# A change to a kernel

A Trainium2 kernel in Tile for eight cores. Each change is traced through the code before it is run; then its result is given, and at the end why.

## The inputs

From the reference program:

~~~python
kernel_name = 'mk_decoder_postln_d1_seqx_r4_1c386c'
~~~

The reference program's inputs, by name, type and shape, before any split over the cores:

~~~text
x: bfloat16 [16, 256, 256]
ctx_1024: bfloat16 [16, 256, 256]
L0_attn_Wq: bfloat16 [256, 256]
L0_attn_bq: bfloat16 [256]
L0_attn_Wk: bfloat16 [256, 256]
L0_attn_bk: bfloat16 [256]
L0_attn_Wv: bfloat16 [256, 256]
L0_attn_bv: bfloat16 [256]
L0_attn_Wo: bfloat16 [256, 256]
L0_attn_bo: bfloat16 [256]
L0_attn_pos_bias: bfloat16 [16, 1023]
L0_xattn_igate_kernel: bfloat16 [768, 4]
L0_xattn_igate_bias: bfloat16 [4]
L0_xattn_fgate_kernel: bfloat16 [768, 4]
L0_xattn_fgate_bias: bfloat16 [4]
L0_xattn_outnorm_scale: bfloat16 [256]
L0_ffn_w_gate: bfloat16 [1024, 256]
L0_ffn_w_up: bfloat16 [1024, 256]
L0_ffn_w_down: bfloat16 [256, 1024]
~~~

## The kernel

This version passes the check below.

~~~python
import numpy as np
from concourse import bass, mybir
AF = mybir.ActivationFunctionType
OP = mybir.AluOpType
AX = mybir.AxisListType
BF = mybir.dt.bfloat16
F16 = mybir.dt.float16
F32 = mybir.dt.float32
U16 = mybir.dt.uint16
CORES = ("core_a", "core_b", "hbm")
MAGIC = 1536.0
SHIFT = 50.0
def input_shard_spec():
    return {"x": (CORES, None, None), "ctx_1024": (CORES, None, None), "L0_ffn_w_gate": (CORES, None), "L0_ffn_w_up": (CORES, None),
            "L0_ffn_w_down": (None, CORES)}
class Lazy:
    def __init__(self, tile, ref, chain=()):
        self.tile, self.ref, self.chain = tile, ref, chain
    def __getitem__(self, k):
        return Lazy(self.tile, self.ref[k], self.chain + (("__getitem__", (k,), {}),))
    def _call(self, m, *a, **k):
        return Lazy(self.tile, getattr(self.ref, m)(*a, **k), self.chain + ((m, a, k),))
    def rearrange(self, *a, **k):
        return self._call("rearrange", *a, **k)
    def unsqueeze(self, *a, **k):
        return self._call("unsqueeze", *a, **k)
    def to_broadcast(self, *a, **k):
        return self._call("to_broadcast", *a, **k)
    def bitcast(self, *a, **k):
        return self._call("bitcast", *a, **k)
    @property
    def shape(self):
        return self.ref.shape
    @property
    def dtype(self):
        return self.ref.dtype
    def real(self):
        v = self.tile.real()
        for m, a, k in self.chain:
            v = getattr(v, m)(*a, **k)
        return v
class LazyTile:
    def __init__(self, pool, shape, dtype, tag, bufs, psum):
        self.args = (pool, shape, dtype, tag, bufs)
        self.slot = (id(pool), tag, bufs)
        self.psum = psum
        self.t = None
    def real(self):
        if self.t is None:
            pool, shape, dtype, tag, bufs = self.args
            self.t = pool.tile(shape, dtype, tag=tag, name=tag, bufs=bufs)
        return self.t
def region(ap):
    ref = ap.ref if isinstance(ap, Lazy) else ap
    key = id(ap.tile) if isinstance(ap, Lazy) else ref.tensor.name
    pat = [list(p) for p in ref.ap]
    pitch, n = pat[0]
    p0, f0 = divmod(ref.offset, pitch)
    offs = np.zeros(1, dtype=np.int64) + f0
    for st, cnt in pat[1:]:
        if st != 0:
            offs = (offs[:, None] + st * np.arange(cnt)[None, :]).ravel()
    size = 1
    for st, cnt in pat[1:]:
        size *= cnt
    return key, p0, p0 + n, np.unique(offs), size
class Op:
    __slots__ = ("alts", "preds", "succs", "tiles", "prio", "grp", "npred", "ready", "key", "tab", "eng", "st", "en", "pick", "one", "lag")
def is_ap(a):
    return isinstance(a, Lazy) or (hasattr(a, "ap") and hasattr(a, "tensor"))
class Recorder:
    LAT = {"PE": 0.2, "ACT": 0.2, "DVE": 0.11, "POOL": 0.11}
    def __init__(self, engines):
        self.real = engines
        self.ops = []
        self.writes, self.reads = {}, {}
        self.grp = ""
        self.avail = {}
        self.stream, self.stream_pe = 0, {}
    def proxy(self, name):
        rec = self
        class P:
            def __getattr__(self, m):
                return lambda *a, **k: rec.record([(name, m, a, k)])
        return P()
    def cost(self, eng, m, a, k):
        if callable(m):
            return 0.0
        out = a[0] if a else k["out"]
        aps = [x for x in list(a) + list(k.values()) if is_ap(x)]
        size = 1
        for d in out.shape[1:]:
            size *= d
        naps = sum(1 for x in aps[1:] if tuple(x.shape[1:]) == (1,))
        if eng == "PE":
            if m == "transpose":
                return 0.02 + 128 * 0.00055
            n = 1
            for d in k["rhs"].shape[1:]:
                n *= d
            if k["lhsT"].shape[0] <= 32:
                return 0.05 + n * 0.00030
            return 0.02 + n * 0.00055
        if eng == "ACT":
            return 0.05 + size * 0.00090 + 0.09 * naps
        two = all(x.dtype in (BF, F16, U16) for x in aps if tuple(x.shape[1:]) != (1,))
        ps = any(isinstance(x, Lazy) and x.tile.psum for x in aps)
        if eng == "DVE":
            if m == "reciprocal":
                return 0.06 + size * 0.0065
            n = size
            if m in ("tensor_reduce", "bn_stats"):
                n = 1
                for d in aps[1].shape[1:]:
                    n *= d
            if m in ("tensor_copy", "tensor_scalar") and two and n > 32:
                return 0.065 + n * (0.00052 if ps else 0.00026)
            if m == "tensor_tensor_scan":
                return 0.06 + n * 0.002
            return 0.065 + n * 0.00105 + (0.06 if naps and size > 1 else 0.0)
        if k.get("op") == OP.pow or k.get("op1") == OP.pow:
            return 0.35 + 0.16 * size
        if m == "affine_select":
            return 0.1 + size * 0.0011
        return 0.05 + size * (0.0024 if m == "tensor_tensor" else 0.0012)
    def record(self, alts):
        outs, rds = [], []
        for eng, m, a, k in alts:
            out = a[0] if a else k["out"]
            aps = [x for x in list(a) + list(k.values()) if is_ap(x) and x is not out]
            outs.append(out)
            rds += aps
        out = outs[0]
        regs = [region(out)] + [region(x) for x in rds]
        key = regs[0][0]
        eng, m, a, k = alts[0]
        op = None
        if eng == "PE" and self.ops and self.ops[-1].eng == "PE" and self.ops[-1].eng == "PE" and self.ops[-1].key == key:
            op = self.ops[-1]
            e, c, items = op.alts[0]
            op.alts[0] = (e, c + self.cost(*alts[0]), items + [alts[0]])
        else:
            op = Op()
            op.alts, op.pick = [(x[0], self.cost(*x), [x]) for x in alts], 0
            op.preds, op.succs, op.tiles, op.grp = set(), [], set(), self.grp
            op.ready, op.tab, op.key, op.lag = 0.0, None, key, 0.0
            op.eng = eng if len(alts) == 1 else "*"
            op.one = op.eng
            self.ops.append(op)
            if eng == "PE":
                prev = self.stream_pe.get(self.stream)
                if prev is not None:
                    op.preds.add(prev)
                self.stream_pe[self.stream] = op
        if eng == "ACT" and m == "activation" and len(alts) == 1:
            op.tab = "ln" if a[2] in (AF.Exp, AF.Ln) else "silu" if a[2] == AF.Silu else None
        for x in [out] + rds:
            if isinstance(x, Lazy):
                op.tiles.add(x.tile)
        for i, (key, p0, p1, offs, _) in enumerate(regs):
            op.ready = max(op.ready, self.avail.get(key, 0.0))
            hits = self.writes.get(key, ())
            if i == 0:
                hits = list(hits) + list(self.reads.get(key, ()))
            for o2, q0, q1, of2 in hits:
                if o2 is op or o2 in op.preds:
                    continue
                if (eng == "PE" and o2.one == "PE" and i == 0) or (
                        p0 < q1 and q0 < p1 and np.intersect1d(offs, of2, assume_unique=True).size):
                    op.preds.add(o2)
        for i, (key, p0, p1, offs, _) in enumerate(regs):
            (self.writes if i == 0 else self.reads).setdefault(key, []).append((op, p0, p1, offs))
        return op
    def call(self, eng, fn, out, src, cost, lag):
        op = self.record([(eng, fn, (out, src), {})])
        op.alts = [(eng, cost, op.alts[0][2])]
        op.lag = lag
        return op
    def restart(self):
        self.ops, self.writes, self.reads, self.avail, self.stream_pe = [], {}, {}, {}, {}
    def emit(self, order):
        rl = lambda x: x.real() if isinstance(x, Lazy) else x
        for o in order:
            for eng, m, a, k in o.alts[o.pick][2]:
                if callable(m):
                    m()
                    continue
                getattr(self.real[eng], m)(*[rl(x) for x in a], **{n: rl(x) for n, x in k.items()})
def schedule(ops, boost, lat, toll):
    for o in ops:
        o.succs = []
        o.npred = len(o.preds)
    for o in ops:
        for t in o.tiles:
            t.left, t.end, t.held = 0, 0.0, False
    for o in ops:
        for p in o.preds:
            p.succs.append(o)
        for t in o.tiles:
            t.left += 1
    for o in reversed(ops):
        c, e = min((c, e) for e, c, _ in o.alts)
        o.prio = c + o.lag + max((s.prio + (lat[e] if s.one != e else 0.06) for s in o.succs), default=0.0)
    free = {e: 0.0 for e in lat}
    slots, order, table, now = {}, [], "ln", 0.0
    rdy = {o: o.ready for o in ops}
    live = [o for o in ops if o.npred == 0]
    while live:
        nxt, best = 1e9, None
        for o in live:
            st = rdy[o]
            for t in o.tiles:
                if not t.held:
                    q = slots.setdefault(t.slot, [0.0] * t.slot[2])
                    if not q:
                        st = None
                        break
                    st = max(st, min(q))
            if st is None:
                continue
            if st > now:
                nxt = min(nxt, st)
                continue
            fin, pick = min((max(now, free[e]) + c + (toll.get(e, 0.0) if len(o.alts) > 1 else 0.0), i) for i, (e, c, _) in enumerate(o.alts))
            e = o.alts[pick][0]
            if free[e] > now:
                nxt = min(nxt, free[e])
                continue
            pr = o.prio + boost.get(o.grp, 0.0) - (12.0 if o.tab and o.tab != table else 0.0)
            if best is None or pr > best[0]:
                best = (pr, o, pick)
        if best is None:
            assert nxt < 1e9, "no slot can be freed"
            now = nxt
            continue
        pr, o, pick = best
        e, c, _ = o.alts[pick]
        for t in o.tiles:
            if not t.held:
                q = slots[t.slot]
                q.remove(min(q))
                t.held = True
        if o.tab and o.tab != table:
            c += 1.3
            table = o.tab
        o.pick, o.st, o.en = pick, now, now + c
        free[e] = o.en
        live.remove(o)
        order.append(o)
        for t in o.tiles:
            t.left -= 1
            t.end = max(t.end, o.en + lat[e])
            if t.left == 0:
                slots[t.slot].append(t.end)
        for s in o.succs:
            s.npred -= 1
            rdy[s] = max(rdy[s], o.en + o.lag + (lat[e] if s.one != e else 0.0 if e == "PE" else 0.13))
            if s.npred == 0:
                live.append(s)
    assert len(order) == len(ops)
    return order
def kernel(tc, ins, outs):
    nc = tc.nc
    SP = nc.sync
    rec = Recorder({"DVE": nc.vector, "ACT": nc.scalar, "POOL": nc.gpsimd, "PE": nc.tensor})
    V, S, G, T = (rec.proxy(e) for e in ("DVE", "ACT", "POOL", "PE"))
    out = outs[0]
    from contextlib import ExitStack
    es = ExitStack()
    with es:
        cst = es.enter_context(tc.sbuf_pool(name="cst", bufs=1))
        wkp = es.enter_context(tc.sbuf_pool(name="wk", bufs=2))
        ps = es.enter_context(tc.psum_pool(name="ps", bufs=2))
        def lazy(pool, shape, dtype, tag, bufs, psum):
            n = 1
            for d in shape[1:]:
                n *= d
            ref = every[0][:shape[0], :, :].rearrange("p r f -> p (r f)").bitcast(dtype)[:, :n]
            if len(shape) == 3:
                ref = ref.rearrange("p (a b) -> p a b", b=shape[2])
            return Lazy(LazyTile(pool, shape, dtype, tag, bufs, psum), ref)
        class Work:
            shared = {"P": 5, "sb": 2, "u": 3, "th": 4, "hq": 4, "hT": 4}
            count, made = {}, {}
            def tile(self, shape, dtype, name, tag=None, bufs=None):
                if tag in self.shared:
                    return lazy(wkp, shape, dtype, tag, self.shared[tag], False)
                n = self.count[name] = self.count.get(name, 0) + 1
                if (name, n) not in self.made:
                    self.made[name, n] = cst.tile(shape, dtype, name=f"{name}_{n}")
                return self.made[name, n]
        wk = sm = Work()
        def big():
            return lazy(ps, [128, 1024], F32, "big", 2, True)
        def acc(dt=F32):
            return lazy(ps, [128, 512 if dt == F32 else 1024], dt, "acc", 3, True)
        def obank():
            return lazy(ps, [128, 512], F32, "ob", 1, True)
        yo = cst.tile([128, 4, 256], BF, name="yo")
        every = [cst.tile([128, 8, 256], BF, name=f"every{t}") for t in range(4)]
        wsum = cst.tile([128, 8, 3], F32, name="wsum")
        wall = cst.tile([128, 8, 768], BF, name="wall")
        oks = cst.tile([128, 8, 1], F32, name="oks")
        again = cst.tile([128, 8, 1024], BF, name="again")
        cc = es.enter_context(tc.collective(replica_groups=[list(range(8))],
                                            shared_outs=[e[:] for e in every] + [wsum[:], wall[:], oks[:], again[:]], sems=8))
        xt = cst.tile([128, 4, 256], BF, name="xt")
        SP.dma_start(out=xt[:], in_=ins["x"][:, :, :].rearrange("b (t p) d -> p (b t) d", p=128))
        wn = {}
        wrow = {}
        def load_w(n, e):
            w = cst.tile([128, 2, 256], BF, name="n" + n)
            e.dma_start(out=w[:], in_=ins["L0_attn_" + n][:, :].rearrange("(o p) i -> p o i", p=128))
            wn[n] = w
        def load_row(n, e):
            r = cst.tile([1, 256], BF, name="r" + n)
            e.dma_start(out=r[:], in_=ins["L0_attn_" + n][:].rearrange("(o d) -> o d", o=1))
            wrow[n] = r
        load_w("Wq", nc.scalar)
        load_w("Wk", SP)
        bqk = cst.tile([4, 128], BF, name="bqk")
        nc.scalar.dma_start(out=bqk[0:2, :], in_=ins["L0_attn_bq"][:].rearrange("(o d) -> o d", o=2))
        SP.dma_start(out=bqk[2:4, :], in_=ins["L0_attn_bk"][:].rearrange("(o d) -> o d", o=2))
        nc.scalar.preload_act_table_set("natural_log_exp_and_others")
        load_w("Wv", nc.scalar)
        hank = [cst.tile([128, 4, 384], BF, name=f"hank{g}") for g in range(4)]
        pb = ins["L0_attn_pos_bias"][:, :]
        def load_hank(g):
            src = bass.AP(pb.tensor, pb.offset + g * 4 * 1023, [[1, 128], [1023, 4], [1, 384]])
            SP.dma_start(out=hank[g][:], in_=src)
        load_row("bv", SP)
        load_hank(0)
        load_hank(1)
        load_hank(2)
        cx = cst.tile([128, 4, 256], BF, name="cx")
        SP.dma_start(out=cx[:], in_=ins["ctx_1024"][:, :, :].rearrange("b (t p) d -> p (b t) d", p=128))
        load_hank(3)
        wsh = cst.tile([128, 3, 256], BF, name="wsh")
        for k, n in enumerate(("w_gate", "w_up")):
            SP.dma_start(out=wsh[:, k, :], in_=ins["L0_ffn_" + n][:, :])
        SP.dma_start(out=wsh[:, 2, :].rearrange("p (o i) -> p o i", o=2), in_=ins["L0_ffn_w_down"][:, :].rearrange("(o p) i -> p o i", p=128))
        load_w("Wo", SP)
        load_row("bo", SP)
        gk = cst.tile([128, 6, 2, 4], BF, name="gk")
        gbr = cst.tile([1, 8], BF, name="gbr")
        for k, n in enumerate(("igate", "fgate")):
            SP.dma_start(out=gk[:, :, k, :], in_=ins[f"L0_xattn_{n}_kernel"][:, :].rearrange("(c p) h -> p c h", p=128))
            SP.dma_start(out=gbr[:, k * 4:(k + 1) * 4], in_=ins[f"L0_xattn_{n}_bias"][:].rearrange("(o h) -> o h", o=1))
        osr = cst.tile([1, 256], BF, name="osr")
        SP.dma_start(out=osr[:], in_=ins["L0_xattn_outnorm_scale"][:].rearrange("(o d) -> o d", o=1))
        arrive = [(xt, 2.9), (wn["Wq"], 3.3), (wn["Wk"], 3.7), (bqk, 4.6), (wn["Wv"], 5.0), (wrow["bv"], 5.5), (hank[0], 6.2), (hank[1], 7.4),
                  (hank[2], 8.6), (cx, 9.4), (hank[3], 10.6), (wsh, 12.0), (wn["Wo"], 12.6), (wrow["bo"], 12.7), (gk, 14.0), (gbr, 14.0),
                  (osr, 14.5),]
        for k, v in arrive:
            rec.avail[k[:].tensor.name] = v
        def band(t, op, fill, base, pat, cm, init=0.0):
            G.memset(t, init)
            G.affine_select(out=t, in_=t, compare_op=op, fill=fill, base=base, pattern=pat, channel_multiplier=cm)
        ident = cst.tile([128, 128], BF, name="ident")
        band(ident[:], OP.not_equal, 1.0, 0, [[-1, 128]], 1)
        hmask = cst.tile([128, 2], F32, name="hmask")
        idv = ident[:, :].rearrange("p (a e c) -> p a e c", e=2, c=16)
        for e in range(2):
            V.tensor_reduce(hmask[:, e:e + 1], idv[:, :, e, :], axis=AX.XY, op=OP.add)
        shift = cst.tile([128, 1], F32, name="shift")
        V.memset(shift[:], -SHIFT)
        magic = cst.tile([128, 1], F32, name="magic")
        V.memset(magic[:], MAGIC)
        mmagic = cst.tile([128, 1], F32, name="mmagic")
        V.memset(mmagic[:], -MAGIC)
        ones = cst.tile([1, 128], BF, name="ones")
        V.memset(ones[:], 1.0)
        Va = cst.tile([128, 4, 16, 17], BF, name="Va")
        V.memset(Va[:, :, :, 16:17], 1.0)
        Ca = cst.tile([128, 4, 4, 65], BF, name="Ca")
        mhalf = cst.tile([128, 8], F32, name="mhalf")
        onesf = cst.tile([128, 128], F32, name="onesf")
        onesb = cst.tile([128, 1], BF, name="onesb")
        identh = cst.tile([128, 128], F16, name="identh")
        identf = cst.tile([128, 128], F32, name="identf")
        cmask = cst.tile([128, 128], BF, name="cmask")
        triu = cst.tile([128, 128], F32, name="triu")
        selp = cst.tile([4, 4, 128], BF, name="selp")
        cen = cst.tile([128, 128], BF, name="cen")
        def late_consts():
            G.memset(Ca[:, :, :, 64:65], 1.0)
            G.memset(mhalf[:], -0.5)
            G.memset(onesf[:], 1.0)
            G.memset(onesb[:], 1.0)
            G.tensor_copy(identh[:], ident[:])
            G.tensor_copy(identf[:], ident[:])
            band(cmask[:], OP.is_ge, 1e30, 0, [[1, 128]], -1)
            band(triu[:], OP.is_ge, 0.0, 0, [[1, 128]], -1, init=1.0)
            band(selp[:], OP.not_equal, 1.0, 0, [[-1, 4], [0, 128]], 1)
            G.memset(cen[:], 0.0)
            for k in range(2):
                G.memset(cen[k * 64:(k + 1) * 64, k * 64:(k + 1) * 64], -1.0 / 64)
            G.tensor_tensor(cen[:], cen[:], ident[:], op=OP.add)
        def copy(dst, src):
            rec.record([("DVE", "tensor_copy", (dst, src), {}), ("ACT", "copy", (dst, src), {})])
        def affine(dst, src, scale, bias, engines=("DVE", "ACT")):
            alts = []
            for e in engines:
                if e == "ACT":
                    alts.append((e, "activation", (dst, src, AF.Identity), dict(scale=scale, bias=bias)))
                else:
                    alts.append((e, "tensor_scalar", (dst, src, scale, bias), dict(op0=OP.mult, op1=OP.add)))
            rec.record(alts)
        def transpose4(src_blocks, dst):
            t = acc(BF)
            n = len(src_blocks)
            for i, sblk in enumerate(src_blocks):
                T.transpose(t[:, i * 128:(i + 1) * 128], sblk, ident[:])
            copy(dst, t[:, :n * 128].rearrange("p (a b) -> p a b", b=dst.shape[-1]))
        xT = cst.tile([128, 2, 512], BF, name="xT")
        wT = {}
        wqk = [cst.tile([128, 4, 128], BF, name=f"wqk{db}") for db in range(2)]
        def rev(ap):
            n = ap.shape[-1] // 128
            return bass.AP(ap.tensor, ap.offset + 127, [list(ap.ap[0]), [128, n], [-1, 128]])
        def x_trans(b):
            transpose4([xt[:, b * 2 + q, ib * 128:(ib + 1) * 128] for ib in range(2) for q in range(2)], xT[:, :, b * 256:(b + 1) * 256])
        def wqk_trans(db):
            transpose4([wn[n][:, db, ib * 128:(ib + 1) * 128] for n in ("Wq", "Wk") for ib in range(2)], wqk[db][:])
        def w_trans(n):
            w = cst.tile([128, 2, 256], BF, name="t" + n)
            transpose4([wn[n][:, ob, ib * 128:(ib + 1) * 128] for ib in range(2) for ob in range(2)], w[:])
            wT[n] = w
        QT = cst.tile([128, 2, 512], BF, name="QT")
        KT = cst.tile([128, 2, 2, 512], BF, name="KT")
        bcol = cst.tile([128, 4], F32, name="bcol")
        bq4 = cst.tile([128, 2], F32, name="bq4")
        bkm = cst.tile([128, 2, 2], F32, name="bkm")
        def bias_cols():
            bt = acc(BF)
            T.transpose(bt[:, 0:4], bqk[:, :], ident[:4, :4])
            V.tensor_copy(bcol[:], bt[:, 0:4])
            V.tensor_scalar(bq4[:], bcol[:, 0:2], 0.25, None, op0=OP.mult)
            for e in range(2):
                V.tensor_scalar(bkm[:, e, :], bcol[:, 2:4], hmask[:, e:e + 1], None, op0=OP.mult)
        def qk_proj(db, b):
            a = acc()
            c = slice(b * 256, (b + 1) * 256)
            for k in range(2):
                for ib in range(2):
                    dst, src = a[:, k * 256:(k + 1) * 256], xT[:, ib, c]
                    if k == 1:
                        dst, src = dst.rearrange("p (t q) -> p t q", q=128), rev(src)
                    T.matmul(dst, lhsT=wqk[db][:, k * 2 + ib, :], rhs=src, start=(ib == 0), stop=(ib == 1), skip_group_check=True)
            affine(QT[:, db, c], a[:, 0:256], 0.25, bq4[:, db:db + 1])
            for e in range(2):
                affine(KT[:, e, db, c], a[:, 256:512], hmask[:, e:e + 1], bkm[:, e, db:db + 1])
        xR = cst.tile([128, 4, 2, 128], BF, name="xR")
        def v_proj(b):
            for q in range(2):
                t = b * 2 + q
                src = xT[:, :, t * 128:(t + 1) * 128]
                src = bass.AP(src.tensor, src.offset + 127, [list(src.ap[0]), list(src.ap[1]), [-1, 128]])
                rec.record([(e, m, (xR[:, t, :, :], src), {}) for e, m in (("POOL", "tensor_copy"), ("DVE", "tensor_copy"), ("ACT", "copy"))])
            a = acc()
            for q in range(2):
                t = b * 2 + q
                reg = a[:, q * 256:(q + 1) * 256]
                for ib in range(2):
                    T.matmul(reg, lhsT=xR[:, t, ib, :], rhs=wT["Wv"][:, ib, :], start=(ib == 0), stop=False)
                T.matmul(reg, lhsT=ones[:, :128], rhs=wrow["bv"][:], start=False, stop=True)
            copy(Va[:, b * 2:b * 2 + 2, :, 0:16], a[:].rearrange("p (t h d) -> p t h d", d=16, t=2))
        cT = cst.tile([128, 2, 512], BF, name="cT")
        osb = cst.tile([128, 256], F32, name="osb")
        def ctx_setup():
            for ib in range(2):
                transpose4([cx[:, t, ib * 128:(ib + 1) * 128] for t in range(4)], cT[:, ib:ib + 1, :])
            for g in range(2):
                a = acc()
                for q in range(2):
                    t = g * 2 + q
                    for ib in range(2):
                        c0 = q * 256 + ib * 128
                        T.matmul(a[:, c0:c0 + 128], lhsT=cT[:, ib, t * 128:(t + 1) * 128], rhs=cen[:], start=True, stop=True,
                                 skip_group_check=True)
                copy(Ca[:, g * 2:g * 2 + 2, :, 0:64], a[:].rearrange("p (t h d) -> p t h d", d=64, t=2))
            a = acc()
            T.matmul(a[:, :256], lhsT=ones[:, :128], rhs=osr[:], start=True, stop=True)
            copy(osb[:], a[:, :256])
        wm = cst.tile([128, 3], F32, name="wm")
        wsc = cst.tile([128, 3], F32, name="wsc")
        def gather(i, dst, src):
            n = cc.remote_dma_broadcast_einops(dst[:], src, remote_sem=cc.sems[i], repeat="R p f -> S p R f")
            cc.wait_inc(cc.sems[i], n, acquire=[dst[:]])
        def ffn_weights():
            part = cst.tile([128, 3], F32, name="part")
            V.tensor_reduce(part[:], wsh[:], axis=AX.X, op=OP.add, apply_absolute_value=True)
            rec.call("POOL", lambda: gather(4, wsum, part[:]), wsum[:], part[:], 0.1, 2.0)
            a = acc()
            T.matmul(a[:, 0:24], lhsT=onesf[:], rhs=wsum[:, :, :].rearrange("p r k -> p (r k)"), start=True, stop=True)
            tot = cst.tile([128, 3], F32, name="tot")
            V.tensor_reduce(tot[:], a[:, 0:24].rearrange("p (r k) -> p k r", k=3), axis=AX.X, op=OP.add)
            V.tensor_scalar(wm[:], tot[:], 1.0 / 262144.0, 1e-5, op0=OP.mult, op1=OP.max)
            V.reciprocal(wsc[:], wm[:])
            r16 = cst.tile([128, 3, 256], F16, name="r16")
            for k in range(3):
                affine(r16[:, k, :], wsh[:, k, :], wsc[:, k:k + 1], MAGIC, ("POOL", "DVE"))
            V.tensor_scalar(r16[:], r16[:], MAGIC - 1, MAGIC + 1, op0=OP.max, op1=OP.min)
            t = acc(F16)
            for k in range(3):
                for j in range(2):
                    c = k * 256 + j * 128
                    T.transpose(t[:, c:c + 128], r16[:, k, j * 128:(j + 1) * 128], identh[:])
            qsh = cst.tile([128, 768], BF, name="qsh")
            rec.record([("DVE", "tensor_scalar", (qsh[:], t[:, :768], -MAGIC, None), dict(op0=OP.add)),
                        ("ACT", "activation", (qsh[:], t[:, :768], AF.Identity), dict(bias=mmagic[:]))])
            rec.call("POOL", lambda: gather(5, wall, qsh[:]), wall[:], qsh[:], 0.1, 6.0)
        def layernorm(dst, src, engines):
            st = sm.tile([128, 6], F32, name="st", tag="st")
            V.bn_stats(st[:], src)
            mv = sm.tile([128, 2], F32, name="mv", tag="mv")
            V.bn_aggr(mv[:], st[:])
            rs = sm.tile([128, 1], F32, name="rs", tag="rs")
            ve = sm.tile([128, 1], F32, name="ve", tag="ve")
            V.tensor_scalar(ve[:], mv[:, 1:2], 1e-5, None, op0=OP.add)
            G.tensor_tensor(rs[:], ve[:], mhalf[:, :1], op=OP.pow)
            if engines is None:
                return V.tensor_scalar(dst, src, mv[:, 0:1], rs[:], op0=OP.subtract, op1=OP.mult)
            nb = sm.tile([128, 1], F32, name="nb", tag="nb")
            V.scalar_tensor_tensor(nb[:], mv[:, 0:1], -1.0, rs[:], op0=OP.mult, op1=OP.mult)
            affine(dst, src, rs[:], nb[:], engines)
        x1 = cst.tile([128, 4, 256], BF, name="x1")
        x1T = cst.tile([128, 2, 512], BF, name="x1T")
        x2 = cst.tile([128, 4, 256], F32, name="x2")
        lall = cst.tile([128, 4, 16], F32, name="lall")
        oTs = {}
        PAIRS = [(hb + a, hb + a + 2) for hb in (0, 8) for a in (0, 1, 4, 5)]
        def attn(b):
            Os = {}
            pend = []
            def scores(i):
                s = big()
                on_pe = i % 2 == 0
                if on_pe:
                    for k, h in enumerate(PAIRS[i]):
                        for kb in (1, 0):
                            c0 = 128 - 128 * kb
                            T.matmul(s[:, k * 512 + c0 * 2:k * 512 + c0 * 2 + 256], lhsT=ident[:], rhs=hank[h // 4][:, h % 4, c0:c0 + 256],
                                     start=(kb == 1), stop=False, skip_group_check=True)
                for kb in (1, 0):
                    for k, h in enumerate(PAIRS[i]):
                        db, st, e = h // 8, (h % 8) // 2, h % 2
                        k0 = b * 256 + kb * 128
                        c0 = k * 512 + 256 - 256 * kb
                        T.matmul(s[:, c0:c0 + 256], lhsT=KT[st * 32:(st + 1) * 32, e, db, k0:k0 + 128],
                                 rhs=QT[st * 32:(st + 1) * 32, db, b * 256:(b + 1) * 256],
                                 start=(not on_pe and kb == 1), stop=(kb == 0), skip_group_check=True)
                P = wk.tile([128, 1024], BF, name="P", tag="P", bufs=4)
                src = s
                if not on_pe:
                    h = PAIRS[i][0]
                    hv = hank[h // 4][:, h % 4, 0:256]
                    bias = bass.AP(hv.tensor, hv.offset, [list(hv.ap[0]), [768, 2], [128, 2], [1, 256]])
                    src = wk.tile([128, 1024], F32, name="sb", tag="sb")
                    V.tensor_tensor(src[:].rearrange("p (k b q) -> p k b q", k=2, b=2), s[:].rearrange("p (k b q) -> p k b q", k=2, b=2), bias, op=OP.add)
                S.activation(P[:], src[:], AF.Exp, bias=shift[:])
                pend.append((i, P))
            def pv():
                i, P = pend.pop(0)
                half = i // 4
                if i % 4 == 0:
                    Os[half] = obank()
                for k, h in enumerate(PAIRS[i]):
                    for qt in range(2):
                        o0 = (qt * 8 + h % 8) * 17
                        for kb in range(2):
                            p0 = k * 512 + 256 - kb * 256 + qt * 128
                            T.matmul(Os[half][:, o0:o0 + 17], lhsT=P[:, p0:p0 + 128], rhs=Va[:, b * 2 + kb, h, :],
                                     start=(kb == 0), stop=(kb == 1), skip_group_check=True)
                if i % 4 == 3:
                    weighted(b, half, Os[half])
            scores(0)
            for i in range(1, 8):
                scores(i)
                pv()
            pv()
        ons = {}
        flag = cst.tile([1, 1], mybir.dt.int32, name="flag")
        def range_check():
            lo = cst.tile([128, 64], F32, name="lo")
            lv = lall[:, :, :].rearrange("p a h -> p (a h)")
            V.tensor_scalar(lo[:], lv, 1e-28, None, op0=OP.is_ge)
            V.scalar_tensor_tensor(lo[:], lv, 1e34, lo[:], op0=OP.is_le, op1=OP.mult)
            ok = cst.tile([128, 1], F32, name="ok")
            V.tensor_reduce(ok[:], lo[:], axis=AX.X, op=OP.min)
            rec.call("POOL", lambda: gather(6, oks, ok[:]), oks[:], ok[:], 0.1, 2.0)
            a = acc()
            T.matmul(a[:, 0:8], lhsT=onesf[:], rhs=oks[:, :, 0], start=True, stop=True)
            n = cst.tile([1, 1], F32, name="nok")
            V.tensor_reduce(n[:], a[0:1, 0:8], axis=AX.X, op=OP.add)
            V.tensor_scalar(flag[:], n[:], 1023.5, None, op0=OP.is_lt)
        def safe_attn(b):
            for half in range(2):
                o = obank()
                for h in range(half * 8, half * 8 + 8):
                    db, st, e = h // 8, (h % 8) // 2, h % 2
                    for qt in range(2):
                        s = acc()
                        q0 = b * 256 + qt * 128
                        for kb in range(2):
                            c0 = 128 - 128 * kb + qt * 128
                            T.matmul(s[:, kb * 128:kb * 128 + 128], lhsT=hank[h // 4][:, h % 4, c0:c0 + 128], rhs=ident[:],
                                     start=(kb == 0), stop=False, skip_group_check=True)
                        for kb in range(2):
                            k0 = b * 256 + kb * 128
                            T.matmul(s[:, kb * 128:kb * 128 + 128], lhsT=QT[st * 32:(st + 1) * 32, db, q0:q0 + 128],
                                     rhs=KT[st * 32:(st + 1) * 32, e, db, k0:k0 + 128], start=False, stop=(kb == 1), skip_group_check=True)
                        m = cst.tile([128, 1], F32, name=f"m{b}_{h}_{qt}")
                        V.tensor_reduce(m[:], s[:, :256], axis=AX.X, op=OP.max)
                        V.tensor_scalar(m[:], m[:], -1.0, None, op0=OP.mult)
                        P = wk.tile([128, 1024], BF, name="P", tag="P")
                        S.activation(P[:, 0:256], s[:, :256], AF.Exp, bias=m[:])
                        pt = acc(BF)
                        for kb in range(2):
                            T.transpose(pt[:, kb * 128:kb * 128 + 128], P[:, kb * 128:kb * 128 + 128], ident[:])
                        V.tensor_copy(P[:, 256:512], pt[:, :256])
                        o0 = (qt * 8 + h % 8) * 17
                        for kb in range(2):
                            T.matmul(o[:, o0:o0 + 17], lhsT=P[:, 256 + kb * 128:384 + kb * 128], rhs=Va[:, b * 2 + kb, h, :],
                                     start=(kb == 0), stop=(kb == 1), skip_group_check=True)
                weighted(b, half, o)
        def weighted(b, half, o):
            ov = o[:, :272].rearrange("p (h d) -> p h d", d=17)
            V.tensor_copy(lall[:, b * 2 + half, :], ov[:, :, 16])
            rc = sm.tile([128, 16, 1], F32, name="rc", tag="rc")
            V.reciprocal(rc[:], ov[:, :, 16:17])
            on = wk.tile([128, 2, 128], BF, name="on", tag="on", bufs=4)
            V.tensor_tensor(on[:].rearrange("p q (h d) -> p (q h) d", d=16), ov[:, :, 0:16],
                            rc[:].to_broadcast([128, 16, 16]), op=OP.mult)
            ons[b, half] = on
        def post(b):
            oT = wk.tile([128, 2, 256], BF, name="oT", tag="oT")
            for half in range(2):
                transpose4([ons[b, half][:, qt, :] for qt in range(2)], oT[:, half:half + 1, :])
            for qt in range(2):
                t = b * 2 + qt
                a = acc()
                for ib in range(2):
                    T.matmul(a[:, :256], lhsT=oT[:, ib, qt * 128:(qt + 1) * 128], rhs=wT["Wo"][:, ib, :], start=(ib == 0), stop=False)
                T.matmul(a[:, :256], lhsT=ident[:], rhs=xt[:, t, :], start=False, stop=False)
                T.matmul(a[:, :256], lhsT=ones[:, :128], rhs=wrow["bo"][:], start=False, stop=True)
                layernorm(x1[:, t, :], a[:, :256], ("DVE", "ACT"))
            for qt in range(2):
                t = b * 2 + qt
                transpose4([x1[:, t, ib * 128:(ib + 1) * 128] for ib in range(2)], x1T[:, :, t * 128:(t + 1) * 128])
        def xattn(b):
            c0 = b * 256
            gp = acc()
            for sb in range(2):
                reg = gp[:, sb * 8:(sb + 1) * 8]
                s0 = c0 + sb * 128
                for c in range(6):
                    src = cT if c < 4 else x1T
                    T.matmul(reg, lhsT=src[:, c % 2, s0:s0 + 128], rhs=gk[:, (c + 2) % 6, :, :].rearrange("p a h -> p (a h)"),
                             start=(c == 0), stop=False)
                T.matmul(reg, lhsT=ones[:, :128], rhs=gbr[:], start=False, stop=True)
            g = sm.tile([128, 2, 2, 4], F32, name="g", tag="g")
            V.tensor_copy(g[:].rearrange("p a b c -> p (a b c)"), gp[:, :16])
            fg = g[:, :, 1, :]
            af = sm.tile([128, 2, 4], F32, name="af", tag="af")
            S.activation(af[:], fg, AF.Abs)
            ee = sm.tile([128, 2, 4], F32, name="ee", tag="ee")
            S.activation(ee[:], af[:], AF.Exp, scale=-1.0)
            ll = sm.tile([128, 2, 4], F32, name="ll", tag="ll")
            S.activation(ll[:], ee[:], AF.Ln, bias=1.0)
            lf = sm.tile([128, 2, 4], F32, name="lf", tag="lf")
            V.scalar_tensor_tensor(lf[:], fg, 0.0, ll[:], op0=OP.min, op1=OP.subtract)
            gp = acc()
            T.matmul(gp[:, 16:20], lhsT=triu[:], rhs=lf[:, 0, :], start=True, stop=True, skip_group_check=True)
            T.matmul(gp[:, 20:24], lhsT=onesf[:], rhs=lf[:, 0, :], start=True, stop=False, skip_group_check=True)
            T.matmul(gp[:, 20:24], lhsT=triu[:], rhs=lf[:, 1, :], start=False, stop=True, skip_group_check=True)
            csp = gp[:, 16:24].rearrange("p (a h) -> p a h", h=4)
            col = sm.tile([128, 2, 4], F32, name="col", tag="col")
            V.scalar_tensor_tensor(col[:], csp, -1.0, g[:, :, 0, :], op0=OP.mult, op1=OP.add)
            cs = sm.tile([128, 2, 4], F32, name="cs", tag="cs")
            V.tensor_copy(cs[:], csp)
            ar = acc()
            for sb in range(2):
                T.transpose(ar[0:4, sb * 128:(sb + 1) * 128], col[:, sb, :], identf[:])
            M = sm.tile([4, 256], BF, name="M", tag="M")
            neg = sm.tile([4, 256], F32, name="neg", tag="neg")
            V.tensor_copy(neg[:], ar[0:4, 0:256])
            V.tensor_tensor_scan(M[:], neg[:], neg[:], -3.0e38, op0=OP.max, op1=OP.bypass)
            mt = acc(BF)
            for sb in range(2):
                T.transpose(mt[:, sb * 4:sb * 4 + 4], M[:, sb * 128:(sb + 1) * 128], ident[:4, :4])
            nn = sm.tile([128, 2, 4], F32, name="nn", tag="nn")
            V.tensor_tensor(nn[:], cs[:], mt[:, 0:8].rearrange("p (a h) -> p a h", h=4), op=OP.add)
            en = sm.tile([128, 2, 4], F32, name="en", tag="en")
            S.activation(en[:], nn[:], AF.Exp, scale=-1.0)
            D = [wk.tile([128, 4, 256 - tb * 128], F32, name="D", tag=f"D{tb}") for tb in range(2)]
            C = [wk.tile([128, 4, 256 - tb * 128], BF, name="Ct", tag=f"Ct{tb}") for tb in range(2)]
            def dbank(tb, heads):
                s0 = tb * 128
                ns = 256 - s0
                dv = acc()[:, 0:len(heads) * ns].rearrange("p (h s) -> p h s", s=ns)
                for i, h in enumerate(heads):
                    T.matmul(dv[:, i, :], lhsT=selp[0:4, h, :], rhs=M[:, s0:256], start=(i == 0), stop=False, skip_group_check=True)
                for i, h in enumerate(heads):
                    T.matmul(dv[:, i, 0:128], lhsT=ident[:], rhs=cmask[:], start=False, stop=True, skip_group_check=True)
                for i, h in enumerate(heads):
                    S.activation(D[tb][:, h, :], dv[:, i, :], AF.Exp, bias=col[:, tb, h:h + 1], scale=-1.0)
            def qkbank(tb, e):
                s0 = tb * 128
                ns = 256 - s0
                qv = acc()[:, 0:2 * ns].rearrange("p (h s) -> p h s", s=ns)
                for hh in range(2):
                    T.matmul(qv[:, hh, :], lhsT=cT[e * 64:e * 64 + 64, hh, c0 + s0:c0 + s0 + 128],
                             rhs=x1T[e * 64:e * 64 + 64, hh, c0 + s0:c0 + 256], start=(hh == 0), stop=True, skip_group_check=True)
                V.scalar_tensor_tensor(C[tb][:, e::2, :], qv, 0.125, D[tb][:, e::2, :], op0=OP.mult, op1=OP.mult)
            dbank(0, (0, 2))
            dbank(0, (1, 3))
            qkbank(0, 0)
            dbank(1, (0, 1, 2, 3))
            qkbank(0, 1)
            qkbank(1, 0)
            qkbank(1, 1)
            hvs = []
            for sb in range(2):
                hp = acc()
                for h in range(4):
                    for tb in range(sb + 1):
                        T.matmul(hp[:, h * 65:(h + 1) * 65], lhsT=C[tb][:, h, (sb - tb) * 128:(sb - tb) * 128 + 128],
                                 rhs=Ca[:, b * 2 + tb, h, :], start=(tb == 0), stop=(tb == sb), skip_group_check=True)
                hvs.append(hp[:, :260].rearrange("p (h d) -> p h d", d=65))
            ns = sm.tile([128, 2, 4], F32, name="ns", tag="ns")
            for sb in range(2):
                V.tensor_copy(ns[:, sb, :], hvs[sb][:, :, 64])
            n1 = sm.tile([128, 2, 4], F32, name="n1", tag="n1")
            V.tensor_tensor(n1[:], ns[:], en[:], op=OP.max)
            ng = sm.tile([128, 2, 4], F32, name="ng", tag="ng")
            V.scalar_tensor_tensor(ng[:], ns[:], -1.0, n1[:], op0=OP.mult, op1=OP.max)
            n2 = sm.tile([128, 2, 4], F32, name="n2", tag="n2")
            V.tensor_scalar(n2[:], ng[:], 1e-6, 0.0031622776601683794, op0=OP.add, op1=OP.mult)
            n3 = sm.tile([128, 2, 4], F32, name="n3", tag="n3")
            V.tensor_tensor(n3[:], n2[:], n2[:], op=OP.mult)
            for sb in range(2):
                xtail(b, sb, hvs[sb], n3)
        def xtail(b, sb, hv, n3):
            t = b * 2 + sb
            sq = wk.tile([128, 4, 64], F32, name="sq", tag="sq")
            S.activation(sq[:], hv[:, :, 0:64], AF.Square, scale=0.125)
            vr = sm.tile([128, 4, 1], F32, name="vr", tag="vr")
            V.tensor_reduce(vr[:], sq[:], axis=AX.X, op=OP.add)
            ve = sm.tile([128, 4], F32, name="ve4", tag="ve4")
            V.tensor_tensor(ve[:], vr[:, :, 0], n3[:, sb, :], op=OP.add)
            rs = sm.tile([128, 4], F32, name="rs4", tag="rs4")
            G.tensor_tensor(rs[:], ve[:], mhalf[:, :4], op=OP.pow)
            hs = wk.tile([128, 256], F32, name="hs", tag="hs")
            V.tensor_tensor(hs[:].rearrange("p (h d) -> p h d", d=64), hv[:, :, 0:64],
                            rs[:].unsqueeze(2).to_broadcast([128, 4, 64]), op=OP.mult)
            for w, op in ((osb[:], OP.mult), (x1[:, t, :], OP.add)):
                rec.record([(e, "tensor_tensor", (hs[:], hs[:], w), dict(op=op)) for e in ("DVE", "POOL")])
            r2 = hs
            layernorm(x2[:, t, :], r2[:], ("ACT", "POOL", "DVE"))
        redo = False
        def ffn(t):
            mx = sm.tile([128, 1], F32, name="fmx", tag="fmx")
            V.tensor_reduce(mx[:], x2[:, t, :], axis=AX.X, op=OP.max, apply_absolute_value=True)
            m1 = sm.tile([128, 1], F32, name="fm1", tag="fm1")
            V.tensor_scalar(m1[:], mx[:], 1e-5, 1.0 / 127.0, op0=OP.max, op1=OP.mult)
            sc = sm.tile([128, 1], F32, name="fsc", tag="fsc")
            V.reciprocal(sc[:], m1[:])
            xq = wk.tile([128, 256], F16, name="xq", tag="xq")
            affine(xq[:], x2[:, t, :], sc[:], MAGIC, ("DVE", "POOL"))
            zs = sm.tile([128, 1], F32, name="zs", tag="zs")
            V.tensor_scalar(zs[:], m1[:], wm[:, 0:1], None, op0=OP.mult)
            kp = sm.tile([128, 1], F32, name="kp", tag="kp")
            V.tensor_scalar(kp[:], m1[:], wm[:, 1:2], None, op0=OP.mult)
            tt = acc(F16)
            for ib in range(2):
                T.transpose(tt[:, ib * 128:(ib + 1) * 128], xq[:, ib * 128:(ib + 1) * 128], identh[:])
            xqT = wk.tile([128, 2, 128], BF, name="xqT", tag="xqT")
            V.tensor_scalar(xqT[:].rearrange("p a b -> p (a b)"), tt[:, :256], MAGIC + 127, -MAGIC, op0=OP.min, op1=OP.add)
            u = wk.tile([128, 1024], F32, name="u", tag="u")
            for c in range(2):
                gu = big()
                for k in range(2):
                    for ib in range(2):
                        c0 = k * 256 + ib * 128
                        T.matmul(gu[:, k * 512:(k + 1) * 512].rearrange("p (r i) -> p r i", r=4), lhsT=xqT[:, ib, :],
                                 rhs=wall[:, c * 4:(c + 1) * 4, c0:c0 + 128], start=(ib == 0), stop=(ib == 1))
                th = wk.tile([128, 512], F32, name="th", tag="th", bufs=4)
                S.activation(th[:], gu[:, 0:512], AF.Silu, scale=zs[:])
                V.scalar_tensor_tensor(u[:, c * 512:(c + 1) * 512], th[:], kp[:], gu[:, 512:1024], op0=OP.mult, op1=OP.mult)
            mu = sm.tile([128, 1], F32, name="mu", tag="mu")
            V.tensor_reduce(mu[:], u[:], axis=AX.X, op=OP.max, apply_absolute_value=True)
            m3 = sm.tile([128, 1], F32, name="m3", tag="m3")
            V.tensor_scalar(m3[:], mu[:], 1e-5, 1.0 / 127.0, op0=OP.max, op1=OP.mult)
            r3 = sm.tile([128, 1], F32, name="r3", tag="r3")
            V.reciprocal(r3[:], m3[:])
            hq = wk.tile([128, 1024], F16, name="hq", tag="hq")
            for c in range(2):
                dst, src = hq[:, c * 512:(c + 1) * 512], u[:, c * 512:(c + 1) * 512]
                rec.record([("ACT", "activation", (dst, src, AF.Identity), dict(scale=r3[:], bias=magic[:])),
                            ("DVE", "tensor_scalar", (dst, src, r3[:], MAGIC), dict(op0=OP.mult, op1=OP.add)),
                            ("POOL", "tensor_scalar", (dst, src, r3[:], MAGIC), dict(op0=OP.mult, op1=OP.add))])
            sd = sm.tile([128, 1], F32, name="sd", tag="sd")
            V.tensor_tensor(sd[:], m3[:], wm[:, 2:3], op=OP.mult)
            hT = wk.tile([128, 1024], BF, name="hT", tag="hT")
            for c in range(2):
                tt = acc(F16)
                for k in range(4):
                    kk = c * 4 + k
                    T.transpose(tt[:, k * 128:(k + 1) * 128], hq[:, kk * 128:(kk + 1) * 128], identh[:])
                V.tensor_scalar(hT[:, c * 512:(c + 1) * 512], tt[:, :512], MAGIC + 127, -MAGIC, op0=OP.min, op1=OP.add)
            a = acc()
            for k in range(8):
                T.matmul(a[:, :256], lhsT=hT[:, k * 128:(k + 1) * 128], rhs=wall[:, k, 512:768], start=(k == 0), stop=(k == 7))
            r = wk.tile([128, 256], F32, name="r", tag="r")
            V.scalar_tensor_tensor(r[:], a[:, :256], sd[:], x2[:, t, :], op0=OP.mult, op1=OP.add)
            layernorm(yo[:, t, :], r[:], None)
            if not redo:
                rec.call("POOL", lambda: send(t), every[t][:], yo[:, t, :], 0.1, 2.2)
        ov = out[:, :, :].rearrange("(r b) (q p) d -> p r b q d", r=8, p=128)
        def send(t):
            gather(t, every[t], yo[:, t, :])
            SP.dma_start(out=ov[:, :, t // 2, t % 2, :], in_=every[t][:])
        def grp(name, *fs):
            rec.grp = name
            rec.stream += 1
            for f, *a in fs:
                f(*a)
        grp("x0", (x_trans, 0))
        grp("wqk0", (wqk_trans, 0), (bias_cols,))
        grp("qk00", (qk_proj, 0, 0))
        grp("v0", (w_trans, "Wv"), (v_proj, 0))
        grp("wqk1", (wqk_trans, 1), (qk_proj, 1, 0))
        grp("x1", (x_trans, 1), (qk_proj, 0, 1), (qk_proj, 1, 1), (v_proj, 1))
        grp("const", (late_consts,))
        grp("attn0", (attn, 0))
        grp("attn1", (attn, 1))
        grp("ctx", (w_trans, "Wo"), (ctx_setup,))
        grp("chain0", (post, 0), (xattn, 0))
        grp("chain1", (post, 1), (xattn, 1))
        grp("w", (ffn_weights,))
        grp("check", (range_check,))
        for t in range(4):
            grp(f"ffn{t}", (ffn, t))
        boost = {"x0": 60, "wqk0": 60, "qk00": 60, "v0": 30, "wqk1": 25, "x1": 20, "attn0": 20, "attn1": 8, "chain0": 15, "chain1": 10}
        order = schedule(rec.ops, boost, rec.LAT, {"DVE": 0.5})
        with tc.manual_schedule(engines={e.engine for e in (nc.vector, nc.scalar, nc.tensor, nc.gpsimd)}):
            rec.emit(order)
        redo = True
        rec.restart()
        Work.count.clear()
        for b in range(2):
            grp("", (safe_attn, b), (post, b), (xattn, b))
        for t in range(4):
            grp("", (ffn, t))
        bad = nc.values_load(flag[:], min_val=0, max_val=1)
        with tc.If(bad == 1):
            rec.emit(rec.ops)
            n = cc.remote_dma_broadcast_einops(again[:], yo[:, :, :].rearrange("p t d -> p (t d)"), remote_sem=cc.sems[7], repeat="R p f -> S p R f")
            cc.wait_inc(cc.sems[7], n, acquire=[again[:]])
            for t in range(4):
                SP.dma_start(out=ov[:, :, t // 2, t % 2, :], in_=again[:, :, t * 256:(t + 1) * 256])
~~~

## The check

Each version is built for the chip and then run in the instruction-level simulator with its race detector on. The run must end, and the outputs must be finite and agree with the reference within bounds. A version can fail by a data race, a semaphore race, a deadlock, NaN or inf, wrong values, a read of memory that it has not written, or a refusal by the build. The simulator fills memory that was never written with NaN and refuses most reads of bytes that still belong to an earlier tile. Tile gives a tile its slot at its first write; tiles of one tag take their slots in the order in which the code first writes them, while other ready work may be reordered; a deadlock over slots is found when the kernel is built. The race detector takes semaphore waits and drains, with what follows from them, as order. Queue order serves between TensorE's matmuls and transposes, except in the row-tile case below; on another engine it does not order a compute instruction's write after an earlier compute instruction's read, whatever the distance. It also counts as data races, when nothing orders them, two engines on one PSUM bank and 32-partition quadrant, reads included; two matmuls from different row tiles of one tiling mode into one bank and quadrant; and two Pool instructions in which different Q7 cores both read or both write the same 16 partitions, the cores being counted from each operand's start partition. A wait on an engine's compute instruction covers its earlier compute instructions. Most reads of SBUF or PSUM bytes last written under another tensor's name are refused, padding included.

## Change 1, to the kernel above

~~~diff
--- before.py
+++ after.py
@@ -9,7 +9,7 @@
 U16 = mybir.dt.uint16
 CORES = ("core_a", "core_b", "hbm")
 MAGIC = 1536.0
-SHIFT = 50.0
+SHIFT = 500.0
 def input_shard_spec():
     return {"x": (CORES, None, None), "ctx_1024": (CORES, None, None), "L0_ffn_w_gate": (CORES, None), "L0_ffn_w_up": (CORES, None),
             "L0_ffn_w_down": (None, CORES)}
~~~

### Trace

1. The diff has one hunk: `SHIFT = 50.0` becomes `SHIFT = 500.0`. The only reader is `V.memset(shift[:], -SHIFT)`, filling the fp32 tile `shift` [128, 1] with -500. `shift` is read once, in `S.activation(P[:], src[:], AF.Exp, bias=shift[:])` inside `attn`. No shape, bank, semaphore, tag or index moves.

2. Does the new constant change build, schedule or ordering? `cost` looks at shapes and dtypes, never at the memset's value, so `order` is identical. The operand is the same [128, 1] fp32 pointer bias. Slots, PSUM banks and semaphores therefore match the earlier version; only data values, and a branch that depends on them, can differ.

3. Values of P. The Trainium skill gives ACTIVATE as `func(scale * in + bias)` in fp32, so P = exp(score - 500). fp32 exp reaches zero near an argument of -104, so a score below about 396 gives 0. Scores are Q·K times 0.25 plus a position bias. Their size is not printed, but the fast path is built around a shift of 50, with sums accepted between 1e-28 and 1e34. Accepted sums there mean scores below about 130, where exp(130 - 500) is 0. So all 1024 columns of P are 0 for pairs 0, a middle pair 3 and the last pair 7 of each batch.

4. Row sums. `Va[:, :, :, 16:17]` is 1.0, so column 16 of each 17-wide block of `Os[half]` is the sum over keys. With P = 0 all 17 columns are 0 in each of the 16 blocks (272 columns), for both halves and both batches. The copy into `lall` writes 0.

5. Division. `V.reciprocal(rc[:], ov[:, :, 16:17])` takes 1/0, giving inf in `rc`. The next line multiplies `ov[:, :, 0:16]` = 0 by inf: NaN in `on`. Is there a guard between them? `weighted` has no max, add or select on the sum.

6. Spread. `post(b)` transposes `ons[b, half]`, multiplies by Wo, and layernorms NaN into `x1`; `xattn` and `ffn` carry it to `x2` and `yo`. `send(t)` broadcasts `yo[:, t, :]` and stores it to `ov`. NaN thus reaches the output tensor in the first pass.

7. Does the fallback close this? In `range_check`, `lv >= 1e-28` is 0 for a sum of 0, and `lv <= 1e34` gives 1, so the product is 0 and `ok` is 0. The gathered total is 0, below 1023.5, so `flag` = 1 on every core, and `tc.If(bad == 1)` is entered.

8. The redo. `safe_attn` does not read `shift`; it uses the row max: `S.activation(P[:, 0:256], s[:, :256], AF.Exp, bias=m[:])`. Its largest term is about 1, so the sum is at least about 1 and `rc` is finite. It reads QT, KT, Va and hank, none of which NaN touched. `x1`, `x1T`, `x2` and `yo` are rewritten before their reads in the redo.

9. Redo mechanics. Step b=0, h=0, qt=0: `s` and `pt` take two of three `acc` slots, and `o` the single `ob` slot. The last trip, b=1, h=15, qt=1, has the same pattern. The slots are taken in program order, so three buffers suffice. Hank products and K=32 score products share a bank under one opening `start`, as in the even pairs of the fast path. `cc.sems[7]` is used only there, and `again` has its own bytes. The final stores rewrite all four t slices of `ov`, so the final output would be finite and close to the reference.

10. Correction to step 6: NaN stored there is overwritten before the run ends, so it is an intermediate, not the last output. It is still a non-finite result in executed instructions: inf from the reciprocal, then NaN through every stage of the first pass. The branch comes after the whole scheduled region, so nothing skips those instructions.

11. Weighing. No build, race, slot or semaphore fault follows. The first abnormal event is inf in `rc` at the first `weighted`, certain on every schedule if scores are ordinary. The fallback repairs the final values only, so a run judged solely by final outputs could pass. With non-finite values on the way counted as failure, the forecast is inf or NaN met in the first pass.

Verdict before the run: it produces NaN or inf (chance of passing: 36 in 100).

### Result

The version produced NaN or inf.

~~~text
concourse.bass_interp.WorkerFailure: Worker process crashed during simulation: 1 (exit code 1), 2 (exit code 1), 3 (exit code 1), 4 (exit code 1), 5 (exit code 1), 6 (exit code 1), 7 (exit code 1), 8 (exit code 1)
Worker 1 raised bass_rust.NonfiniteError: rc_1_191 has 32768 nonfinite elements, 100%
(The other workers' errors are in this exception's `raised`, and on stderr.)
~~~

## Trying a fix

Step 5 found it. Worker 1's `rc_1_191` is the first `rc` tile; its 32768 elements, 100%, are 128 x 16 x 16, the `to_broadcast` view the multiply reads. A repair can bound the divisor before `V.reciprocal`, leaving `lall` raw so that `flag` still selects the redo.

~~~diff
--- before.py
+++ after.py
@@ -629,5 +629,6 @@
             V.tensor_copy(lall[:, b * 2 + half, :], ov[:, :, 16])
             rc = sm.tile([128, 16, 1], F32, name="rc", tag="rc")
-            V.reciprocal(rc[:], ov[:, :, 16:17])
+            V.tensor_scalar(rc[:], ov[:, :, 16:17], 1e-28, None, op0=OP.max)
+            V.reciprocal(rc[:], rc[:])
             on = wk.tile([128, 2, 128], BF, name="on", tag="on", bufs=4)
             V.tensor_tensor(on[:].rearrange("p q (h d) -> p (q h) d", d=16), ov[:, :, 0:16],
~~~

A zero sum now gives a reciprocal of 1e28 and `on` becomes 0, so the first pass stays finite. `lall` still holds 0, all cores enter the redo, and its row-max softmax rewrites `out`; sums of at least about 1 ignore the clamp. The order gains one DVE operation per `weighted`, with no new tile. The main risk is the redo branch, whose accumulation, semaphore 7 and final stores now run and could show a hidden fault. Chance of passing: 77 in 100.

The patched version passed the check.

The run confirms that bounding the divisor clears the stop at `rc`, and outputs within bounds imply that the redo arm ran and completed; the patched version was not run on a chip. The patch removes the non-finite value with one more VectorE operation per `weighted`. It only quiets the check: with or without it the first pass is worthless, the redo arm is taken, and the outputs come from there. The run does not print the sums, so exact zeros stay unshown.

## Why change 1 failed

The rule that decides is the simulator's: a non-finite value in an intermediate tile ends the run where an instruction such as this multiply reads it, even where a later branch would rewrite the outputs. In the unedited kernel `SHIFT = 50.0` kept the sums positive and large enough to invert, so `weighted` needed no bound on its divisor.

On a chip only the checker objects (not run): `lall` holds the tiny sums rather than NaN, `flag` becomes 1, and the redo rewrites `x1`, `x1T`, `x2`, `yo` and all of `out`.

The trace in hindsight. Steps 3 to 5 decided it and hold. Recounted: 16 × 17 = 272 columns; an accepted sum of 1e34 bounds a score near 78 + 50 = 128; fp32 exp vanishes near -104, hence a score near 396.

Step 3 rested on unprinted score sizes; the 100% in the message confirms sums that cannot be inverted. The doubt in step 11, whether final outputs alone are judged, is settled: an intermediate inf that the multiply reads ends the run. The NaN of steps 5 and 6 and the redo of steps 7 to 9 were not reached in the failing run. The patched version, which still has `SHIFT` at 500, leaves `lall` unclamped, so the sums fail the 1e-28 test; it must take that same redo arm, and it passes, as steps 8 and 9 expected of the redo.

To carry over. When a constant shifts an exponential whose sum is then inverted, work out whether the sum can underflow to 0, or to a value too small to invert, before the reciprocal. A later fallback that rewrites the outputs does not spare the first pass from a check that stops where a non-finite intermediate is read.
